# A change to a kernel

A Trainium2 kernel in raw Bass. Each change is traced through the code before it is run; then its result is given, and at the end why.

## The inputs

From the reference program:

~~~python
kernel_name = 'mk_dlrm_tower_d1_rec_r8_9862b5'
~~~

The reference program's inputs, by name, type and shape:

~~~text
dense_ctx: float32 [2048, 16]
ids: int32 [2048, 27]
tbl_0: float32 [125000, 128]
tbl_1: float32 [12500, 128]
tbl_2: float32 [12500, 128]
tbl_3: float32 [1250, 128]
tbl_4: float32 [1000, 128]
tbl_5: float32 [1000, 128]
tbl_6: float32 [12500, 128]
tbl_7: float32 [1000, 128]
tbl_8: float32 [12500, 128]
tbl_9: float32 [12500, 128]
tbl_10: float32 [1250, 128]
tbl_11: float32 [1000, 128]
tbl_12: float32 [1250, 128]
tbl_13: float32 [1000, 128]
tbl_14: float32 [1250, 128]
tbl_15: float32 [12500, 128]
tbl_16: float32 [1000, 128]
tbl_17: float32 [12500, 128]
tbl_18: float32 [1000, 128]
tbl_19: float32 [1250, 128]
tbl_20: float32 [1250, 128]
tbl_21: float32 [1000, 128]
tbl_22: float32 [1000, 128]
tbl_23: float32 [1000, 128]
tbl_24: float32 [1250, 128]
tbl_25: float32 [1000, 128]
tbl_26: float32 [1000, 128]
W_top1: float32 [367, 512]
b_top1: float32 [512]
W_top2: float32 [512, 256]
b_top2: float32 [256]
W_top3: float32 [256, 1]
~~~

## The kernel

This version passes the check below.

~~~python
import concourse.bass as bass
from concourse import mybir
from contextlib import ExitStack
BATCH = 2048
FEATURES = 27
TABLE_ROWS = [125000, 12500, 12500, 1250, 1000, 1000, 12500, 1000, 12500, 12500, 1250, 1000, 1250, 1000, 1250, 12500,
              1000, 12500, 1000, 1250, 1250, 1000, 1000, 1000, 1250, 1000, 1000]
DIM = 128
DENSE = 16
HIDDEN1 = 512
HIDDEN2 = 256
P = 128
N_LOOKUP = 10
LOOKUP_ROWS = min(TABLE_ROWS)
LOOKUP = [f for f in range(FEATURES) if TABLE_ROWS[f] == LOOKUP_ROWS][:N_LOOKUP]
GATHER = [f for f in range(FEATURES) if f not in LOOKUP]
PART_ROWS = 8
LOOKUP_PARTS = LOOKUP_ROWS // PART_ROWS
EVEN_PARTS = LOOKUP_PARTS // 16 * 16
TABLE_LOADS = 2 * 16
ORDER = GATHER + LOOKUP
CHUNK = 256
N_CHUNKS = BATCH // CHUNK
GROUP = 4
LANE = CHUNK // GROUP
HALVES = CHUNK // P
COLS = GROUP * FEATURES
HALF_LANE = LANE // HALVES
DIST = (FEATURES - 1) // 2
N_TILES = (9, 9, 8)
K_TILES = len(N_TILES)
PAIR_ROWS = N_TILES[0] * DIST
DENSE_ROWS = (P - PAIR_ROWS, DENSE - (P - PAIR_ROWS), 0)
K_ROWS = tuple(PAIR_ROWS + d for d in DENSE_ROWS)
SLOT_SIZES = (4, 4, 3, 3, 3)
SLOTS = [list(range(sum(SLOT_SIZES[:g]), sum(SLOT_SIZES[:g + 1]))) for g in range(len(SLOT_SIZES))]
N_GATHERS = HALVES * len(SLOTS)
T_PER_BANK = 4
N_GRAMS = LANE // T_PER_BANK
HALF_GRAMS = N_GRAMS // HALVES
GRAMS_EACH = N_GRAMS // 2
UNIT_ROWS = 2
UNITS_PER_TABLE = PART_ROWS // UNIT_ROWS
N_UNITS = N_LOOKUP * UNITS_PER_TABLE
UNIT_RING = 4
ID_PARTS = 5
TABLES_PER_PART = N_LOOKUP // ID_PARTS
UNITS_PER_PART = N_UNITS // ID_PARTS
LOOKUP_BANKS = 2
GATHER_BANKS = 2
STAGES = 4
TABLES_AHEAD = 2
LAYERS = ("layer1", "layer2", "layer3")
EARLY_UNITS = 12
SPLIT_AT = 0.5
LAYERS_AT = (0.66, 0.80, 0.92)
GRAMS_FROM, GRAMS_TO = 0.12, 0.56
def merged(*timed):
    return [event for at, event in sorted((pair for events in timed for pair in events), key=lambda pair: pair[0])]
def spread(events, first=0.0, end=1.0, offset=0.5):
    return [(first + (end - first) * (n + offset) / len(events), event) for n, event in enumerate(events)]
def grams_of(c, h):
    return [("gram", c, h * HALF_GRAMS + b) for b in range(HALF_GRAMS)]
def gathers_of(c, h):
    return [("gather", c, h * len(SLOTS) + g) for g in range(len(SLOTS))]
def first_order():
    return merged(spread([("unit", 0, u) for u in range(N_UNITS)]), spread(gathers_of(0, 0), 0.05, 0.75))
def half_order(c, h):
    if h == 0:
        return merged(spread([("unit", c, u) for u in range(EARLY_UNITS, N_UNITS)]), spread(gathers_of(c, 0), offset=0.6),
                      spread(grams_of(c - 1, 1), GRAMS_FROM, GRAMS_TO))
    events = [spread([("unit", c + 1, u) for u in range(EARLY_UNITS)]), spread(gathers_of(c, 1), offset=0.6),
              spread(grams_of(c, 0), GRAMS_FROM, GRAMS_TO)]
    if c > 0:
        events.append([(SPLIT_AT, ("split", c - 1, None))])
        events.append(list(zip(LAYERS_AT, [(layer, c - 1, None) for layer in LAYERS])))
    return merged(*events)
def last_order():
    c = N_CHUNKS - 1
    order = half_order(c, 0)
    order += merged(spread(gathers_of(c, 1), offset=0.9), spread(grams_of(c, 0), 0.0, 0.5))
    order.append(("split", c - 1, None))
    order += grams_of(c, 1)
    order += [(layer, c - 1, None) for layer in LAYERS]
    return order + [(part, c, None) for part in ("split",) + LAYERS]
def dlrm_tower(nc, dense_t, ids, lookup_ids, tables, w1, b1, w2, b2, w3, y_out):
    fp32, fp32r, i32 = mybir.dt.float32, mybir.dt.float32r, mybir.dt.int32
    ALU, ACT = mybir.AluOpType, mybir.ActivationFunctionType
    o1_tiles, o2_tiles = HIDDEN1 // P, HIDDEN2 // P
    LAYER_BANKS = 2
    TILES_PER_BANK = o1_tiles // LAYER_BANKS
    with ExitStack() as ctx:
        def sbuf(name, shape, dt=fp32):
            return ctx.enter_context(nc.sbuf_tensor(name, shape, dt))
        def psum(name):
            return ctx.enter_context(nc.psum_tensor(name, [P, 512], fp32))
        def semaphore(name):
            return ctx.enter_context(nc.semaphore(name))
        x_dram = nc.dram_tensor("gram_dram", [2, FEATURES, FEATURES, GROUP, LANE], fp32, kind="Internal").ap()
        identity = sbuf("identity", [P, P])
        index = [sbuf(f"index{p}", [P, HALVES, FEATURES], i32) for p in range(2)]
        rows = [sbuf(f"rows{g}", [P, len(SLOTS[g]) * DIM]) for g in range(len(SLOTS))]
        table_hi = sbuf("table_hi", [LOOKUP_PARTS, N_LOOKUP, PART_ROWS, DIM], fp32r)
        table_lo = sbuf("table_lo", [LOOKUP_PARTS, N_LOOKUP, PART_ROWS, DIM], fp32r)
        row_number_int = sbuf("row_number_int", [P, PART_ROWS], i32)
        row_number = sbuf("row_number", [P, PART_ROWS])
        ids_all = [sbuf(f"ids_all{part}", [P, TABLES_PER_PART, CHUNK], i32) for part in range(ID_PARTS)]
        one_hot = [sbuf(f"one_hot{i}", [LOOKUP_PARTS, UNIT_ROWS, CHUNK], fp32r) for i in range(UNIT_RING)]
        emb = [sbuf(f"emb{p}", [P, LANE, FEATURES, GROUP]) for p in range(2)]
        gram = sbuf("gram", [COLS, FEATURES, GROUP, HALF_LANE])
        z = sbuf("z", [P, K_TILES, CHUNK])
        z_hi = sbuf("z_hi", [P, K_TILES, CHUNK], fp32r)
        z_lo = sbuf("z_lo", [P, K_TILES, CHUNK], fp32r)
        w1_hi = sbuf("w1_hi", [P, K_TILES, HIDDEN1], fp32r)
        w1_lo = sbuf("w1_lo", [P, K_TILES, HIDDEN1], fp32r)
        STAGE_COLS = STAGES * PART_ROWS * DIM
        w1_flat = emb[1][:, :, :, :].rearrange("p t f s -> p (t f s)")[:, STAGE_COLS:STAGE_COLS + K_TILES * HIDDEN1]
        w1_sb = w1_flat.rearrange("p (k o) -> p k o", k=K_TILES)
        w2_sb = sbuf("w2_sb", [P, o1_tiles, HIDDEN2])
        w3_sb = sbuf("w3_sb", [P, o2_tiles])
        b1_sb = sbuf("b1_sb", [P, o1_tiles])
        b2_sb = sbuf("b2_sb", [P, o2_tiles])
        h1 = sbuf("h1", [P, o1_tiles, CHUNK])
        h2 = sbuf("h2", [P, o2_tiles, CHUNK])
        y_sb = sbuf("y_sb", [1, CHUNK])
        gather_ps = [psum(f"gather_ps{i}") for i in range(GATHER_BANKS)]
        lookup_ps = [psum(f"lookup_ps{i}")[:, 0:CHUNK] for i in range(LOOKUP_BANKS)]
        gram_ps = [psum(f"gram_ps{i}") for i in range(2)]
        layer_ps = [psum(f"layer_ps{i}") for i in range(LAYER_BANKS)]
        w1_in = semaphore("w1_in")
        weights_in = semaphore("weights_in")
        ident_zero = semaphore("ident_zero")
        consts_ready = semaphore("consts_ready")
        row_number_ready = semaphore("row_number_ready")
        stage_in = [semaphore(f"stage_in{i}") for i in range(STAGES)]
        table_hi_ready = semaphore("table_hi_ready")
        table_lo_ready = semaphore("table_lo_ready")
        index_ready = [semaphore(f"index_ready{p}") for p in range(2)]
        rows_in = [semaphore(f"rows_in{g}") for g in range(len(SLOTS))]
        transposed = semaphore("transposed")
        gather_out = semaphore("gather_out")
        ids_ready = [semaphore(f"ids_ready{part}") for part in range(ID_PARTS)]
        unit_ready = semaphore("unit_ready")
        unit_free = semaphore("unit_free")
        lookup_out = semaphore("lookup_out")
        gram_full = semaphore("gram_full")
        gram_out_act = semaphore("gram_out_act")
        gram_out_dve = semaphore("gram_out_dve")
        x_written = semaphore("x_written")
        z_ready = semaphore("z_ready")
        z_cleared = semaphore("z_cleared")
        z_hi_ready = semaphore("z_hi_ready")
        z_split = semaphore("z_split")
        w1_hi_ready = semaphore("w1_hi_ready")
        w1_split = semaphore("w1_split")
        l1_full = semaphore("l1_full")
        h1_ready = semaphore("h1_ready")
        l2_full = semaphore("l2_full")
        h2_ready = semaphore("h2_ready")
        l3_full = semaphore("l3_full")
        y_ready = semaphore("y_ready")
        y_stored = semaphore("y_stored")
        sp_passed = semaphore("sp_passed")
        pool_passed = semaphore("pool_passed")
        act_passed = semaphore("act_passed")
        ROWS_FREE = len(SLOTS)
        GATHER_FREE = GATHER_BANKS
        LOOKUP_FREE = LOOKUP_BANKS
        GRAM_FREE = 1
        DMA_FREE = 16
        SPLIT_FREE = 1
        W1_EVEN = PAIR_ROWS // 16 * 16 - 16
        W1_LOADS = 2 * 16 * K_TILES
        WEIGHT_LOADS = 16 * 4
        X_WRITES = 16 * GROUP
        Z_READS = 16 * (K_TILES + 3)
        def settle(engine):
            passed = {nc.sync: sp_passed, nc.gpsimd: pool_passed, nc.scalar: act_passed}
            engine.sem_inc(passed[engine], 1)
        def copy_grams(copy, b, done):
            src = gram_ps[b % 2][0:COLS, 0:T_PER_BANK * COLS].rearrange("m (t n s) -> m n s t", s=GROUP, n=FEATURES)
            t = b % HALF_GRAMS * T_PER_BANK
            copy(gram[:, :, :, t:t + T_PER_BANK], src).then_inc(done, 1)
        def stage(i):
            flat = emb[1][:, :, :, :].rearrange("p t f s -> p (t f s)")
            return flat[0:LOOKUP_PARTS, i * PART_ROWS * DIM:(i + 1) * PART_ROWS * DIM]
        loop_order = [event for c in (1, 2) for h in range(HALVES) for event in half_order(c, h)]
        block = ctx.enter_context(nc.Block())
        @block.sync
        def _(sp):
            sp.sem_inc(x_written, DMA_FREE)
            sp.sem_inc(z_ready, DMA_FREE)
            def load_index(c, p):
                src = ids[bass.ds(c * CHUNK, CHUNK), :].rearrange("(h p) f -> p h f", p=P)
                sp.dma_start(index[p][:, :, :], src).then_inc(index_ready[p], 16)
            def load_ids(c, part):
                src = lookup_ids[part * TABLES_PER_PART:(part + 1) * TABLES_PER_PART, bass.ds(c * CHUNK, CHUNK)]
                sp.dma_start(ids_all[part][:, :, :], src.partition_broadcast(P)).then_inc(ids_ready[part], 16)
            def load_table(k):
                src = tables[LOOKUP[k]].rearrange("(p r) d -> p (r d)", r=PART_ROWS)
                for part in (slice(0, EVEN_PARTS), slice(EVEN_PARTS, LOOKUP_PARTS)):
                    sp.dma_start(stage(k % STAGES)[part, :], src[part, :]).then_inc(stage_in[k % STAGES], 16)
            def prefetch_ids(c, part):
                sp.wait_ge(unit_ready, (c - 1) * N_UNITS + (part + 1) * UNITS_PER_PART)
                settle(sp)
                load_ids(c, part)
            def prefetch_index(c, p):
                sp.wait_ge(transposed, (c - 1) * N_GATHERS + ROWS_FREE)
                settle(sp)
                load_index(c, p)
            def load_dense(c):
                sp.wait_ge(z_split, c + SPLIT_FREE)
                settle(sp)
                sp.dma_start(z[PAIR_ROWS:K_ROWS[0], 0, :],
                             dense_t[0:DENSE_ROWS[0], bass.ds(c * CHUNK, CHUNK)]).then_inc(z_ready, 16)
                sp.dma_start(z[PAIR_ROWS:K_ROWS[1], 1, :],
                             dense_t[DENSE_ROWS[0]:DENSE, bass.ds(c * CHUNK, CHUNK)]).then_inc(z_ready, 16)
            def store_grams(c, p, h):
                sp.wait_ge(gram_out_act, c * GRAMS_EACH + (h + 1) * GRAMS_EACH // HALVES + GRAM_FREE)
                sp.wait_ge(gram_out_dve, c * GRAMS_EACH + (h + 1) * GRAMS_EACH // HALVES + GRAM_FREE)
                settle(sp)
                t_half = slice(h * HALF_LANE, (h + 1) * HALF_LANE)
                for s in range(GROUP):
                    sp.dma_start(x_dram[p, :, :, s, t_half], gram[s:COLS:GROUP, :, s, :]).then_inc(x_written, 16)
            def load_pairs(c, p):
                sp.wait_ge(x_written, (c + 1) * HALVES * X_WRITES + DMA_FREE)
                settle(sp)
                diagonal, base = (FEATURES + 1) * CHUNK, p * FEATURES * FEATURES * CHUNK
                for k in range(K_TILES):
                    src = bass.AP(x_dram.tensor, base + sum(N_TILES[:k]) * diagonal + CHUNK,
                                  [[diagonal, N_TILES[k]], [CHUNK, DIST], [1, CHUNK]])
                    sp.dma_start(z[0:N_TILES[k] * DIST, k, :], src).then_inc(z_ready, 16)
                src = bass.AP(x_dram.tensor, base + (DIST + 1) * CHUNK, [[diagonal, DIST], [1, CHUNK]])
                sp.dma_start(z[N_TILES[2] * DIST:PAIR_ROWS, 2, :], src).then_inc(z_ready, 16)
            load_index(0, 0)
            load_table(0)
            load_ids(0, 0)
            load_table(1)
            k0 = 0
            for k in range(K_TILES):
                for part in (slice(0, W1_EVEN), slice(W1_EVEN, K_ROWS[k])):
                    sp.dma_start(w1_sb[part, k, :], w1[k0 + part.start:k0 + part.stop, :]).then_inc(w1_in, 16)
                k0 += K_ROWS[k]
            for k in range(2, STAGES):
                load_table(k)
                load_ids(0, k - 1)
            load_index(1, 1)
            for k in range(STAGES, N_LOOKUP):
                sp.wait_ge(table_hi_ready, k - STAGES + 1)
                sp.wait_ge(table_lo_ready, k - STAGES + 1)
                load_table(k)
                if k - 1 < ID_PARTS:
                    load_ids(0, k - 1)
            for part in range(ID_PARTS):
                prefetch_ids(1, part)
            sp.dma_start(w2_sb[:, :, :], w2.rearrange("(k p) o -> p k o", p=P)).then_inc(weights_in, 16)
            sp.dma_start(w3_sb[:, :], w3).then_inc(weights_in, 16)
            sp.dma_start(b1_sb[:, :], b1).then_inc(weights_in, 16)
            sp.dma_start(b2_sb[:, :], b2).then_inc(weights_in, 16)
            store_grams(0, 0, 0)
            sp.wait_ge(z_cleared, 1)
            def step(c, p):
                prefetch_index(c + 1, 1 - p)
                for part in range(ID_PARTS // 2):
                    prefetch_ids(c + 1, part)
                store_grams(c - 1, 1 - p, 1)
                load_dense(c - 1)
                load_pairs(c - 1, 1 - p)
                for part in range(ID_PARTS // 2, ID_PARTS):
                    prefetch_ids(c + 1, part)
                sp.wait_ge(z_ready, (c - 1) * Z_READS + DMA_FREE)
                store_grams(c, p, 0)
            with sp.Fori(0, N_CHUNKS // 2 - 1) as i:
                step(i * 2 + 1, 1)
                step(i * 2 + 2, 0)
            last = N_CHUNKS - 1
            store_grams(last - 1, 0, 1)
            load_dense(last - 1)
            load_pairs(last - 1, 0)
            sp.wait_ge(z_ready, (last - 1) * Z_READS + DMA_FREE)
            for h in range(HALVES):
                store_grams(last, 1, h)
            load_dense(last)
            load_pairs(last, 1)
            sp.wait_ge(y_stored, 16 * N_CHUNKS + DMA_FREE)
        @block.gpsimd
        def _(pool):
            def gathers(c, p, use):
                pool.wait_ge(index_ready[p], (use + 1) * 16)
                settle(pool)
                for k in range(N_GATHERS):
                    h, g = divmod(k, len(SLOTS))
                    pool.wait_ge(transposed, c * N_GATHERS + k + 1)
                    settle(pool)
                    for j, n in enumerate(SLOTS[g]):
                        f = ORDER[n]
                        pool.indirect_dma_start(
                            rows[g][:, j * DIM:(j + 1) * DIM], None, tables[f],
                            bass.IndirectOffsetOnAxis(index[p][:, h, f:f + 1], 0)).then_inc(rows_in[g], 16)
            nc.gpsimd.iota(row_number_int[:, :], [[1, PART_ROWS]], base=0, channel_multiplier=PART_ROWS
                           ).then_inc(consts_ready, 1)
            nc.gpsimd.memset(identity[:, :], 0.0).then_inc(ident_zero, 1)
            pool.wait_ge(ident_zero, 1)
            nc.gpsimd.affine_select(out=identity[:, :], in_=identity[:, :], compare_op=ALU.not_equal, fill=1.0,
                                    base=0, pattern=[[-1, P]], channel_multiplier=1).then_inc(consts_ready, 1)
            with pool.Fori(0, N_CHUNKS // 2) as i:
                gathers(i * 2, 0, i)
                gathers(i * 2 + 1, 1, i)
        @block.tensor
        def _(pe):
            pe.sem_inc(transposed, ROWS_FREE)
            pe.sem_inc(unit_free, UNIT_RING)
            pe.sem_inc(l1_full, LAYER_BANKS)
            def gather(c, k):
                g = k % len(SLOTS)
                pe.wait_ge(rows_in[g], (c * HALVES + k // len(SLOTS) + 1) * 16 * len(SLOTS[g]))
                pe.wait_ge(gather_out, c * N_GATHERS + k + 1)
                for j in range(len(SLOTS[g])):
                    last = nc.tensor.transpose(gather_ps[k % GATHER_BANKS][:, j * P:(j + 1) * P],
                                               rows[g][:, j * DIM:(j + 1) * DIM], identity[:, :])
                last.then_inc(transposed, 1)
            def lookup_unit(c, u):
                k, part = divmod(u, UNITS_PER_TABLE)
                if part == 0:
                    pe.wait_ge(lookup_out, c * N_LOOKUP + k + 1)
                pe.wait_ge(unit_ready, c * N_UNITS + u + 1)
                for r in range(UNIT_ROWS):
                    row = part * UNIT_ROWS + r
                    for table in (table_hi, table_lo):
                        last = nc.tensor.matmul(lookup_ps[k % LOOKUP_BANKS], table[:, k, row, :],
                                                one_hot[u % UNIT_RING][:, r, :],
                                                start=(row == 0 and table is table_hi),
                                                stop=(row == PART_ROWS - 1 and table is table_lo))
                last.then_inc(unit_free, 1)
            def gram_bank(c, p, b):
                if b % HALF_GRAMS == 0:
                    h = b // HALF_GRAMS
                    pe.wait_ge(gather_out, (c * HALVES + h + 1) * len(SLOTS) + GATHER_FREE)
                    pe.wait_ge(lookup_out, (c + 1) * N_LOOKUP + LOOKUP_FREE)
                pe.wait_ge(gram_out_dve if b % 2 else gram_out_act, c * GRAMS_EACH + b // 2 + 1)
                for t in range(T_PER_BANK):
                    group = emb[p][:, b * T_PER_BANK + t, :, :].rearrange("d f s -> d (f s)")
                    last = nc.tensor.matmul(gram_ps[b % 2][0:COLS, t * COLS:(t + 1) * COLS], group, group,
                                            start=True, stop=True)
                last.then_inc(gram_full, 1)
            def layer1(c):
                pe.wait_ge(z_split, c + 1 + SPLIT_FREE)
                pe.wait_ge(y_ready, c + 1)
                for bank in range(LAYER_BANKS):
                    for j in range(TILES_PER_BANK):
                        o = bank * TILES_PER_BANK + j
                        halves = ((w1_hi, z_hi), (w1_hi, z_lo), (w1_lo, z_hi))
                        products = [(k, w_half, z_half) for k in range(K_TILES) for w_half, z_half in halves]
                        for n, (k, w_half, z_half) in enumerate(products):
                            last = nc.tensor.matmul(layer_ps[bank][:, j * CHUNK:(j + 1) * CHUNK],
                                                    w_half[0:K_ROWS[k], k, o * P:(o + 1) * P],
                                                    z_half[0:K_ROWS[k], k, :],
                                                    start=(n == 0), stop=(n == len(products) - 1))
                    last.then_inc(l1_full, 1)
            def layer2(c):
                for o in range(o2_tiles):
                    for k in range(o1_tiles):
                        if o == 0 and k % TILES_PER_BANK == 0:
                            pe.wait_ge(h1_ready, c * LAYER_BANKS + k // TILES_PER_BANK + 1)
                        last = nc.tensor.matmul(layer_ps[o][:, 0:CHUNK], w2_sb[:, k, o * P:(o + 1) * P], h1[:, k, :],
                                                start=(k == 0), stop=(k == o1_tiles - 1))
                    last.then_inc(l2_full, 1)
            def layer3(c):
                for k in range(o2_tiles):
                    pe.wait_ge(h2_ready, c * o2_tiles + k + 1)
                    last = nc.tensor.matmul(layer_ps[0][0:1, 0:CHUNK], w3_sb[:, k:k + 1], h2[:, k, :],
                                            start=(k == 0), stop=(k == o2_tiles - 1))
                last.then_inc(l3_full, 1)
            def run(c0, p0, order):
                for what, c, k in order:
                    if what == "gram":
                        gram_bank(c0 + c, (p0 + c) % 2, k)
                    elif what == "gather":
                        gather(c0 + c, k)
                    elif what == "unit":
                        lookup_unit(c0 + c, k)
                    elif what == "layer1":
                        layer1(c0 + c)
                    elif what == "layer2":
                        layer2(c0 + c)
                    elif what == "layer3":
                        layer3(c0 + c)
            pe.wait_ge(consts_ready, 2)
            for what, c, k in first_order():
                if what == "gather":
                    gather(c, k)
                else:
                    if c == 0 and k % UNITS_PER_TABLE == 0:
                        pe.wait_ge(table_hi_ready, k // UNITS_PER_TABLE + 1)
                        pe.wait_ge(table_lo_ready, k // UNITS_PER_TABLE + 1)
                    lookup_unit(c, k)
            run(0, 0, half_order(0, 1))
            pe.wait_ge(weights_in, WEIGHT_LOADS)
            pe.wait_ge(w1_split, 1)
            with pe.Fori(0, N_CHUNKS // 2 - 1) as i:
                run(i * 2, 0, loop_order)
            run(0, 0, last_order())
        @block.scalar
        def _(act):
            act.sem_inc(gather_out, GATHER_FREE)
            act.sem_inc(lookup_out, LOOKUP_FREE)
            act.sem_inc(gram_out_act, GRAM_FREE)
            act.sem_inc(y_ready, 1)
            act.sem_inc(y_stored, DMA_FREE)
            def copy_gather(c, p, k):
                h, g = divmod(k, len(SLOTS))
                n0, n = SLOTS[g][0], len(SLOTS[g])
                act.wait_ge(transposed, c * N_GATHERS + k + 1 + ROWS_FREE)
                dst = emb[p][:, h * HALF_LANE:(h + 1) * HALF_LANE, n0:n0 + n, :].rearrange("d t f s -> d f t s")
                src = gather_ps[k % GATHER_BANKS][:, 0:n * P].rearrange("d (f t s) -> d f t s", f=n, s=GROUP)
                nc.scalar.activation(dst, src, ACT.Copy).then_inc(gather_out, 1)
            def copy_lookup(c, p, k):
                act.wait_ge(unit_free, c * N_UNITS + (k + 1) * UNITS_PER_TABLE + UNIT_RING)
                src = lookup_ps[k % LOOKUP_BANKS].rearrange("d (t s) -> d t s", s=GROUP)
                nc.scalar.activation(emb[p][:, :, len(GATHER) + k, :], src, ACT.Copy).then_inc(lookup_out, 1)
            def relu1(c):
                for bank in range(LAYER_BANKS):
                    act.wait_ge(l1_full, (c + 1) * LAYER_BANKS + bank + 1)
                    for j in range(TILES_PER_BANK):
                        o = bank * TILES_PER_BANK + j
                        last = nc.scalar.activation(h1[:, o, :], layer_ps[bank][:, j * CHUNK:(j + 1) * CHUNK],
                                                    ACT.Relu, bias=b1_sb[:, o:o + 1])
                    last.then_inc(h1_ready, 1)
            def relu2(c):
                for o in range(o2_tiles):
                    act.wait_ge(l2_full, c * o2_tiles + o + 1)
                    nc.scalar.activation(h2[:, o, :], layer_ps[o][:, 0:CHUNK], ACT.Relu, bias=b2_sb[:, o:o + 1]
                                         ).then_inc(h2_ready, 1)
            def copy_y(c):
                act.wait_ge(l3_full, c + 1)
                act.wait_ge(y_stored, c * 16 + DMA_FREE)
                nc.scalar.activation(y_sb[:, :], layer_ps[0][0:1, 0:CHUNK], ACT.Copy).then_inc(y_ready, 1)
                act.wait_ge(y_ready, c + 2)
                settle(act)
                act.dma_start(y_out[bass.ds(c * CHUNK, CHUNK), :].rearrange("b o -> o b"),
                              y_sb[:, :]).then_inc(y_stored, 16)
            def run(c0, p0, order):
                for what, c, k in order:
                    if what == "gram":
                        if k % HALF_GRAMS == 0:
                            act.wait_ge(x_written, ((c0 + c) * HALVES + k // HALF_GRAMS) * X_WRITES + DMA_FREE)
                        if k % 2 == 0:
                            act.wait_ge(gram_full, (c0 + c) * N_GRAMS + k + 1)
                            copy_grams(nc.scalar.copy, k, gram_out_act)
                    elif what == "gather":
                        copy_gather(c0 + c, (p0 + c) % 2, k)
                    elif what == "unit":
                        if k % UNITS_PER_TABLE == UNITS_PER_TABLE - 1:
                            copy_lookup(c0 + c, (p0 + c) % 2, k // UNITS_PER_TABLE)
                    elif what == "layer1":
                        relu1(c0 + c)
                    elif what == "layer2":
                        relu2(c0 + c)
                    elif what == "layer3":
                        copy_y(c0 + c)
            def table_high(k):
                act.wait_ge(stage_in[k % STAGES], (k // STAGES + 1) * TABLE_LOADS)
                nc.scalar.activation(table_hi[:, k, :, :].rearrange("p r d -> p (r d)"), stage(k % STAGES), ACT.Copy
                                     ).then_inc(table_hi_ready, 1)
            for n in range(TABLES_AHEAD):
                table_high(n)
            act.wait_ge(w1_in, W1_LOADS)
            for k in range(K_TILES):
                last = nc.scalar.activation(w1_hi[0:K_ROWS[k], k, :], w1_sb[0:K_ROWS[k], k, :], ACT.Copy)
            last.then_inc(w1_hi_ready, 1)
            for what, c, k in first_order():
                table, part = divmod(k, UNITS_PER_TABLE)
                if what == "gather":
                    copy_gather(c, c, k)
                elif part == UNITS_PER_TABLE - 1:
                    if table + TABLES_AHEAD < N_LOOKUP:
                        table_high(table + TABLES_AHEAD)
                    copy_lookup(c, c, table)
            act.wait_ge(table_lo_ready, N_LOOKUP)
            act.wait_ge(w1_split, 1)
            run(0, 0, half_order(0, 1))
            act.wait_ge(weights_in, WEIGHT_LOADS)
            with act.Fori(0, N_CHUNKS // 2 - 1) as i:
                run(i * 2, 0, loop_order)
            run(0, 0, last_order())
        @block.vector
        def _(dve):
            dve.sem_inc(gram_out_dve, GRAM_FREE)
            dve.sem_inc(z_split, SPLIT_FREE)
            def make_unit(c, u):
                k, part = divmod(u, UNITS_PER_TABLE)
                if u % UNITS_PER_PART == 0:
                    dve.wait_ge(ids_ready[u // UNITS_PER_PART], (c + 1) * 16)
                dve.wait_ge(unit_free, c * N_UNITS + u + 1)
                table_ids = ids_all[u // UNITS_PER_PART][0:LOOKUP_PARTS, k % TABLES_PER_PART, :]
                for r in range(UNIT_ROWS):
                    row = part * UNIT_ROWS + r
                    last = nc.vector.tensor_scalar(one_hot[u % UNIT_RING][:, r, :], table_ids,
                                                   row_number[0:LOOKUP_PARTS, row:row + 1], None, ALU.is_equal)
                last.then_inc(unit_ready, 1)
            def table_low(k):
                dve.wait_ge(table_hi_ready, k + 1)
                nc.vector.tensor_tensor(table_lo[:, k, :, :].rearrange("p r d -> p (r d)"), stage(k % STAGES),
                                        table_hi[:, k, :, :].rearrange("p r d -> p (r d)").bitcast(fp32),
                                        ALU.subtract).then_inc(table_lo_ready, 1)
            def split_z(c):
                dve.wait_ge(z_ready, (c + 1) * Z_READS + DMA_FREE)
                dve.wait_ge(l1_full, (c + 1) * LAYER_BANKS)
                nc.vector.tensor_copy(z_hi[:, :, :], z[:, :, :]).then_inc(z_hi_ready, 1)
                dve.wait_ge(z_hi_ready, c + 1)
                nc.vector.tensor_tensor(z_lo[:, :, :], z[:, :, :], z_hi[:, :, :].bitcast(fp32), ALU.subtract
                                        ).then_inc(z_split, 1)
            def run(c0, order, end=None):
                for what, c, k in order:
                    if what == "gram":
                        if k % HALF_GRAMS == 0:
                            dve.wait_ge(x_written, ((c0 + c) * HALVES + k // HALF_GRAMS) * X_WRITES + DMA_FREE)
                        if k % 2 == 1:
                            dve.wait_ge(gram_full, (c0 + c) * N_GRAMS + k + 1)
                            copy_grams(nc.vector.tensor_copy, k, gram_out_dve)
                    elif what == "unit":
                        ahead, u = divmod(k + UNIT_RING, N_UNITS)
                        if end is None or (c + ahead) * N_UNITS + u < end:
                            make_unit(c0 + c + ahead, u)
                    elif what == "split":
                        split_z(c0 + c)
            nc.vector.memset(z[:, :, :], 0.0).then_inc(z_cleared, 1)
            dve.wait_ge(consts_ready, 1)
            nc.vector.tensor_copy(row_number[:, :], row_number_int[:, :]).then_inc(row_number_ready, 1)
            dve.wait_ge(row_number_ready, 1)
            for k in range(N_LOOKUP):
                if k == TABLES_AHEAD:
                    dve.wait_ge(w1_hi_ready, 1)
                    for n in range(K_TILES):
                        last = nc.vector.tensor_tensor(w1_lo[0:K_ROWS[n], n, :], w1_sb[0:K_ROWS[n], n, :],
                                                       w1_hi[0:K_ROWS[n], n, :].bitcast(fp32), ALU.subtract)
                    last.then_inc(w1_split, 1)
                table_low(k)
                for u in range(k * UNITS_PER_TABLE, (k + 1) * UNITS_PER_TABLE):
                    make_unit(0, u)
            for u in range(UNIT_RING):
                make_unit(1, u)
            run(0, half_order(0, 1))
            with dve.Fori(0, N_CHUNKS // 2 - 1) as i:
                run(i * 2, loop_order)
            run(0, last_order(), N_CHUNKS * N_UNITS)
def layer1_row_order():
    order, dense = [], FEATURES * (FEATURES - 1) // 2
    for k in range(K_TILES):
        n0 = sum(N_TILES[:k])
        elements = [n * (FEATURES + 1) + d for n in range(n0, n0 + N_TILES[k]) for d in range(1, DIST + 1)]
        if k == 2:
            elements += [n * (FEATURES + 1) + DIST + 1 for n in range(DIST)]
        for m, n in (divmod(e, FEATURES) for e in elements):
            hi, lo = max(ORDER[n], ORDER[m]), min(ORDER[n], ORDER[m])
            order.append(hi * (hi - 1) // 2 + lo)
        order += list(range(dense, dense + DENSE_ROWS[k]))
        dense += DENSE_ROWS[k]
    return order
def kernel(**inputs):
    import numpy as np
    import concourse.bacc as bacc
    from concourse.bass_utils import run_bass_kernel_spmd
    def columns(v):
        return np.ascontiguousarray(np.asarray(v).reshape(-1, P).T)
    ids = (np.asarray(inputs["ids"]).reshape(N_CHUNKS, GROUP, LANE, FEATURES).transpose(0, 2, 1, 3)
           .reshape(BATCH, FEATURES))
    nc = bacc.Bacc("TRN2", target_bir_lowering=False, num_devices=1, dynamic_dma_scratch_size=8192)
    arrays = {
        "dense_t": np.ascontiguousarray(np.asarray(inputs["dense_ctx"]).T),
        "ids": np.ascontiguousarray(ids),
        "lookup_ids": np.ascontiguousarray(ids.T[LOOKUP]),
        "w1": np.ascontiguousarray(np.asarray(inputs["W_top1"])[layer1_row_order()]),
        "b1": columns(inputs["b_top1"]),
        "w2": np.asarray(inputs["W_top2"]),
        "b2": columns(inputs["b_top2"]),
        "w3": columns(inputs["W_top3"]),
    }
    for f in range(FEATURES):
        arrays[f"tbl_{f}"] = np.asarray(inputs[f"tbl_{f}"])
    aps = {k: nc.dram_tensor(k, v.shape, mybir.dt.from_np(v.dtype), kind="ExternalInput").ap()
           for k, v in arrays.items()}
    y = nc.dram_tensor("y", (BATCH, 1), mybir.dt.float32, kind="ExternalOutput").ap()
    dlrm_tower(nc, aps["dense_t"], aps["ids"], aps["lookup_ids"], [aps[f"tbl_{f}"] for f in range(FEATURES)],
               aps["w1"], aps["b1"], aps["w2"], aps["b2"], aps["w3"], y)
    result = run_bass_kernel_spmd(nc, [arrays], core_ids=[0])
    return result.results[0]["y"]
~~~

## The check

Each version is built for the chip and then run in the instruction-level simulator with its race detector on. The run must end, and the outputs must be finite and agree with the reference within bounds. A version can fail by a data race, a semaphore race, a deadlock, NaN or inf, wrong values, a read of memory that it has not written, or a refusal by the build. The simulator fills memory that was never written with NaN and refuses most reads of bytes that still belong to an earlier tile.

## Change 1, to the kernel above

~~~diff
--- before.py
+++ after.py
@@ -46,15 +46,15 @@
 ID_PARTS = 5
 TABLES_PER_PART = N_LOOKUP // ID_PARTS
 UNITS_PER_PART = N_UNITS // ID_PARTS
+LATE_PART = 4
 LOOKUP_BANKS = 2
 GATHER_BANKS = 2
 STAGES = 4
 TABLES_AHEAD = 2
-LAYERS = ("layer1", "layer2", "layer3")
-EARLY_UNITS = 12
-SPLIT_AT = 0.5
-LAYERS_AT = (0.66, 0.80, 0.92)
-GRAMS_FROM, GRAMS_TO = 0.12, 0.56
+LAYERS = ("split", "layer1", "layer2", "layer3")
+EARLY_UNITS = 24
+GRAMS_FROM, GRAMS_TO = 0.08, 0.94
+LAYERS_AT = (0.40, 0.62, 0.78, 0.90)
 def merged(*timed):
     return [event for at, event in sorted((pair for events in timed for pair in events), key=lambda pair: pair[0])]
 def spread(events, first=0.0, end=1.0, offset=0.5):
@@ -66,23 +66,20 @@
 def first_order():
     return merged(spread([("unit", 0, u) for u in range(N_UNITS)]), spread(gathers_of(0, 0), 0.05, 0.75))
 def half_order(c, h):
-    if h == 0:
-        return merged(spread([("unit", c, u) for u in range(EARLY_UNITS, N_UNITS)]), spread(gathers_of(c, 0), offset=0.6),
-                      spread(grams_of(c - 1, 1), GRAMS_FROM, GRAMS_TO))
-    events = [spread([("unit", c + 1, u) for u in range(EARLY_UNITS)]), spread(gathers_of(c, 1), offset=0.6),
-              spread(grams_of(c, 0), GRAMS_FROM, GRAMS_TO)]
-    if c > 0:
-        events.append([(SPLIT_AT, ("split", c - 1, None))])
-        events.append(list(zip(LAYERS_AT, [(layer, c - 1, None) for layer in LAYERS])))
+    if h == 1:
+        return merged(spread([("unit", c + 1, u) for u in range(EARLY_UNITS)]), spread(gathers_of(c, 1), offset=0.6),
+                      spread(grams_of(c, 0), GRAMS_FROM, GRAMS_TO))
+    events = [spread([("unit", c, u) for u in range(EARLY_UNITS, N_UNITS)]), spread(gathers_of(c, 0), offset=0.6),
+              spread(grams_of(c - 1, 1), GRAMS_FROM, GRAMS_TO)]
+    if c > 1:
+        events.append([(at, (layer, c - 2, None)) for at, layer in zip(LAYERS_AT, LAYERS)])
     return merged(*events)
 def last_order():
     c = N_CHUNKS - 1
-    order = half_order(c, 0)
-    order += merged(spread(gathers_of(c, 1), offset=0.9), spread(grams_of(c, 0), 0.0, 0.5))
-    order.append(("split", c - 1, None))
+    order = merged(spread(gathers_of(c, 1), offset=0.9), spread(grams_of(c, 0), 0.0, 0.4),
+                   spread([(layer, c - 1, None) for layer in LAYERS], 0.4, 0.8))
     order += grams_of(c, 1)
-    order += [(layer, c - 1, None) for layer in LAYERS]
-    return order + [(part, c, None) for part in ("split",) + LAYERS]
+    return order + [(layer, c, None) for layer in LAYERS]
 def dlrm_tower(nc, dense_t, ids, lookup_ids, tables, w1, b1, w2, b2, w3, y_out):
     fp32, fp32r, i32 = mybir.dt.float32, mybir.dt.float32r, mybir.dt.int32
     ALU, ACT = mybir.AluOpType, mybir.ActivationFunctionType
@@ -107,7 +104,7 @@
         ids_all = [sbuf(f"ids_all{part}", [P, TABLES_PER_PART, CHUNK], i32) for part in range(ID_PARTS)]
         one_hot = [sbuf(f"one_hot{i}", [LOOKUP_PARTS, UNIT_ROWS, CHUNK], fp32r) for i in range(UNIT_RING)]
         emb = [sbuf(f"emb{p}", [P, LANE, FEATURES, GROUP]) for p in range(2)]
-        gram = sbuf("gram", [COLS, FEATURES, GROUP, HALF_LANE])
+        gram = [sbuf(f"gram{h}", [COLS, FEATURES, GROUP, HALF_LANE]) for h in range(HALVES)]
         z = sbuf("z", [P, K_TILES, CHUNK])
         z_hi = sbuf("z_hi", [P, K_TILES, CHUNK], fp32r)
         z_lo = sbuf("z_lo", [P, K_TILES, CHUNK], fp32r)
@@ -120,9 +117,11 @@
         w3_sb = sbuf("w3_sb", [P, o2_tiles])
         b1_sb = sbuf("b1_sb", [P, o1_tiles])
         b2_sb = sbuf("b2_sb", [P, o2_tiles])
-        h1 = sbuf("h1", [P, o1_tiles, CHUNK])
-        h2 = sbuf("h2", [P, o2_tiles, CHUNK])
-        y_sb = sbuf("y_sb", [1, CHUNK])
+        h1_rest = sbuf("h1_rest", [P, o1_tiles - K_TILES, CHUNK])
+        h1 = [z[:, k, :] for k in range(K_TILES)] + [h1_rest[:, k, :] for k in range(o1_tiles - K_TILES)]
+        h2_first = sbuf("h2_first", [P, CHUNK])
+        h2 = [h2_first[:, :], h1[0]]
+        y_sb = h1_rest[0:1, 0, :]
         gather_ps = [psum(f"gather_ps{i}") for i in range(GATHER_BANKS)]
         lookup_ps = [psum(f"lookup_ps{i}")[:, 0:CHUNK] for i in range(LOOKUP_BANKS)]
         gram_ps = [psum(f"gram_ps{i}") for i in range(2)]
@@ -168,7 +167,8 @@
         LOOKUP_FREE = LOOKUP_BANKS
         GRAM_FREE = 1
         DMA_FREE = 16
-        SPLIT_FREE = 1
+        L1_FREE = LAYER_BANKS
+        L3_FREE = 1
         W1_EVEN = PAIR_ROWS // 16 * 16 - 16
         W1_LOADS = 2 * 16 * K_TILES
         WEIGHT_LOADS = 16 * 4
@@ -179,23 +179,24 @@
             engine.sem_inc(passed[engine], 1)
         def copy_grams(copy, b, done):
             src = gram_ps[b % 2][0:COLS, 0:T_PER_BANK * COLS].rearrange("m (t n s) -> m n s t", s=GROUP, n=FEATURES)
-            t = b % HALF_GRAMS * T_PER_BANK
-            copy(gram[:, :, :, t:t + T_PER_BANK], src).then_inc(done, 1)
+            h, t = b // HALF_GRAMS, b % HALF_GRAMS * T_PER_BANK
+            copy(gram[h][:, :, :, t:t + T_PER_BANK], src).then_inc(done, 1)
         def stage(i):
             flat = emb[1][:, :, :, :].rearrange("p t f s -> p (t f s)")
             return flat[0:LOOKUP_PARTS, i * PART_ROWS * DIM:(i + 1) * PART_ROWS * DIM]
-        loop_order = [event for c in (1, 2) for h in range(HALVES) for event in half_order(c, h)]
+        first_steps = half_order(0, 1) + half_order(1, 0)
+        loop_steps = [event for c in (1, 2) for event in half_order(c, 1) + half_order(c + 1, 0)]
         block = ctx.enter_context(nc.Block())
         @block.sync
         def _(sp):
             sp.sem_inc(x_written, DMA_FREE)
             sp.sem_inc(z_ready, DMA_FREE)
             def load_index(c, p):
-                src = ids[bass.ds(c * CHUNK, CHUNK), :].rearrange("(h p) f -> p h f", p=P)
-                sp.dma_start(index[p][:, :, :], src).then_inc(index_ready[p], 16)
+                sp.dma_start(index[p][:, :, :].rearrange("p h f -> p (h f)"), ids[bass.ds(c * P, P), :]).then_inc(index_ready[p], 16)
             def load_ids(c, part):
-                src = lookup_ids[part * TABLES_PER_PART:(part + 1) * TABLES_PER_PART, bass.ds(c * CHUNK, CHUNK)]
-                sp.dma_start(ids_all[part][:, :, :], src.partition_broadcast(P)).then_inc(ids_ready[part], 16)
+                src = lookup_ids[bass.ds(c, 1), part, :].rearrange("c b -> (c b)")
+                sp.dma_start(ids_all[part][:, :, :].rearrange("p k b -> p (k b)"), src.partition_broadcast(P)
+                             ).then_inc(ids_ready[part], 16)
             def load_table(k):
                 src = tables[LOOKUP[k]].rearrange("(p r) d -> p (r d)", r=PART_ROWS)
                 for part in (slice(0, EVEN_PARTS), slice(EVEN_PARTS, LOOKUP_PARTS)):
@@ -209,7 +210,7 @@
                 settle(sp)
                 load_index(c, p)
             def load_dense(c):
-                sp.wait_ge(z_split, c + SPLIT_FREE)
+                sp.wait_ge(l3_full, c + L3_FREE)
                 settle(sp)
                 sp.dma_start(z[PAIR_ROWS:K_ROWS[0], 0, :],
                              dense_t[0:DENSE_ROWS[0], bass.ds(c * CHUNK, CHUNK)]).then_inc(z_ready, 16)
@@ -221,7 +222,7 @@
                 settle(sp)
                 t_half = slice(h * HALF_LANE, (h + 1) * HALF_LANE)
                 for s in range(GROUP):
-                    sp.dma_start(x_dram[p, :, :, s, t_half], gram[s:COLS:GROUP, :, s, :]).then_inc(x_written, 16)
+                    sp.dma_start(x_dram[p, :, :, s, t_half], gram[h][s:COLS:GROUP, :, s, :]).then_inc(x_written, 16)
             def load_pairs(c, p):
                 sp.wait_ge(x_written, (c + 1) * HALVES * X_WRITES + DMA_FREE)
                 settle(sp)
@@ -257,19 +258,22 @@
             sp.dma_start(w3_sb[:, :], w3).then_inc(weights_in, 16)
             sp.dma_start(b1_sb[:, :], b1).then_inc(weights_in, 16)
             sp.dma_start(b2_sb[:, :], b2).then_inc(weights_in, 16)
-            store_grams(0, 0, 0)
             sp.wait_ge(z_cleared, 1)
+            def next_chunk(c, p):
+                prefetch_index(c + 2, p)
+                for part in range(LATE_PART - 1):
+                    prefetch_ids(c + 2, part)
+                store_grams(c, p, 0)
+                prefetch_ids(c + 2, LATE_PART - 1)
             def step(c, p):
-                prefetch_index(c + 1, 1 - p)
-                for part in range(ID_PARTS // 2):
+                store_grams(c - 1, 1 - p, 1)
+                for part in range(LATE_PART, ID_PARTS):
                     prefetch_ids(c + 1, part)
-                store_grams(c - 1, 1 - p, 1)
                 load_dense(c - 1)
                 load_pairs(c - 1, 1 - p)
-                for part in range(ID_PARTS // 2, ID_PARTS):
-                    prefetch_ids(c + 1, part)
                 sp.wait_ge(z_ready, (c - 1) * Z_READS + DMA_FREE)
-                store_grams(c, p, 0)
+                next_chunk(c, p)
+            next_chunk(0, 0)
             with sp.Fori(0, N_CHUNKS // 2 - 1) as i:
                 step(i * 2 + 1, 1)
                 step(i * 2 + 2, 0)
@@ -310,7 +314,8 @@
         def _(pe):
             pe.sem_inc(transposed, ROWS_FREE)
             pe.sem_inc(unit_free, UNIT_RING)
-            pe.sem_inc(l1_full, LAYER_BANKS)
+            pe.sem_inc(l1_full, L1_FREE)
+            pe.sem_inc(l3_full, L3_FREE)
             def gather(c, k):
                 g = k % len(SLOTS)
                 pe.wait_ge(rows_in[g], (c * HALVES + k // len(SLOTS) + 1) * 16 * len(SLOTS[g]))
@@ -344,7 +349,7 @@
                                             start=True, stop=True)
                 last.then_inc(gram_full, 1)
             def layer1(c):
-                pe.wait_ge(z_split, c + 1 + SPLIT_FREE)
+                pe.wait_ge(z_split, c + 1)
                 pe.wait_ge(y_ready, c + 1)
                 for bank in range(LAYER_BANKS):
                     for j in range(TILES_PER_BANK):
@@ -362,13 +367,13 @@
                     for k in range(o1_tiles):
                         if o == 0 and k % TILES_PER_BANK == 0:
                             pe.wait_ge(h1_ready, c * LAYER_BANKS + k // TILES_PER_BANK + 1)
-                        last = nc.tensor.matmul(layer_ps[o][:, 0:CHUNK], w2_sb[:, k, o * P:(o + 1) * P], h1[:, k, :],
+                        last = nc.tensor.matmul(layer_ps[o][:, 0:CHUNK], w2_sb[:, k, o * P:(o + 1) * P], h1[k],
                                                 start=(k == 0), stop=(k == o1_tiles - 1))
                     last.then_inc(l2_full, 1)
             def layer3(c):
                 for k in range(o2_tiles):
                     pe.wait_ge(h2_ready, c * o2_tiles + k + 1)
-                    last = nc.tensor.matmul(layer_ps[0][0:1, 0:CHUNK], w3_sb[:, k:k + 1], h2[:, k, :],
+                    last = nc.tensor.matmul(layer_ps[0][0:1, 0:CHUNK], w3_sb[:, k:k + 1], h2[k],
                                             start=(k == 0), stop=(k == o2_tiles - 1))
                 last.then_inc(l3_full, 1)
             def run(c0, p0, order):
@@ -394,11 +399,11 @@
                         pe.wait_ge(table_hi_ready, k // UNITS_PER_TABLE + 1)
                         pe.wait_ge(table_lo_ready, k // UNITS_PER_TABLE + 1)
                     lookup_unit(c, k)
-            run(0, 0, half_order(0, 1))
+            run(0, 0, first_steps)
             pe.wait_ge(weights_in, WEIGHT_LOADS)
             pe.wait_ge(w1_split, 1)
             with pe.Fori(0, N_CHUNKS // 2 - 1) as i:
-                run(i * 2, 0, loop_order)
+                run(i * 2, 0, loop_steps)
             run(0, 0, last_order())
         @block.scalar
         def _(act):
@@ -419,31 +424,32 @@
                 src = lookup_ps[k % LOOKUP_BANKS].rearrange("d (t s) -> d t s", s=GROUP)
                 nc.scalar.activation(emb[p][:, :, len(GATHER) + k, :], src, ACT.Copy).then_inc(lookup_out, 1)
             def relu1(c):
+                act.wait_ge(y_stored, c * 16 + DMA_FREE)
                 for bank in range(LAYER_BANKS):
-                    act.wait_ge(l1_full, (c + 1) * LAYER_BANKS + bank + 1)
+                    act.wait_ge(l1_full, c * LAYER_BANKS + bank + 1 + L1_FREE)
                     for j in range(TILES_PER_BANK):
                         o = bank * TILES_PER_BANK + j
-                        last = nc.scalar.activation(h1[:, o, :], layer_ps[bank][:, j * CHUNK:(j + 1) * CHUNK],
+                        last = nc.scalar.activation(h1[o], layer_ps[bank][:, j * CHUNK:(j + 1) * CHUNK],
                                                     ACT.Relu, bias=b1_sb[:, o:o + 1])
                     last.then_inc(h1_ready, 1)
             def relu2(c):
                 for o in range(o2_tiles):
                     act.wait_ge(l2_full, c * o2_tiles + o + 1)
-                    nc.scalar.activation(h2[:, o, :], layer_ps[o][:, 0:CHUNK], ACT.Relu, bias=b2_sb[:, o:o + 1]
+                    nc.scalar.activation(h2[o], layer_ps[o][:, 0:CHUNK], ACT.Relu, bias=b2_sb[:, o:o + 1]
                                          ).then_inc(h2_ready, 1)
             def copy_y(c):
-                act.wait_ge(l3_full, c + 1)
-                act.wait_ge(y_stored, c * 16 + DMA_FREE)
-                nc.scalar.activation(y_sb[:, :], layer_ps[0][0:1, 0:CHUNK], ACT.Copy).then_inc(y_ready, 1)
+                act.wait_ge(l3_full, c + 1 + L3_FREE)
+                nc.scalar.activation(y_sb, layer_ps[0][0:1, 0:CHUNK], ACT.Copy).then_inc(y_ready, 1)
                 act.wait_ge(y_ready, c + 2)
                 settle(act)
                 act.dma_start(y_out[bass.ds(c * CHUNK, CHUNK), :].rearrange("b o -> o b"),
-                              y_sb[:, :]).then_inc(y_stored, 16)
+                              y_sb).then_inc(y_stored, 16)
             def run(c0, p0, order):
                 for what, c, k in order:
                     if what == "gram":
-                        if k % HALF_GRAMS == 0:
-                            act.wait_ge(x_written, ((c0 + c) * HALVES + k // HALF_GRAMS) * X_WRITES + DMA_FREE)
+                        if k % HALF_GRAMS == 0 and c > 0:
+                            stores = (c0 + (c - 1)) * HALVES + k // HALF_GRAMS + 1
+                            act.wait_ge(x_written, stores * X_WRITES + DMA_FREE)
                         if k % 2 == 0:
                             act.wait_ge(gram_full, (c0 + c) * N_GRAMS + k + 1)
                             copy_grams(nc.scalar.copy, k, gram_out_act)
@@ -478,15 +484,14 @@
                     copy_lookup(c, c, table)
             act.wait_ge(table_lo_ready, N_LOOKUP)
             act.wait_ge(w1_split, 1)
-            run(0, 0, half_order(0, 1))
+            run(0, 0, first_steps)
             act.wait_ge(weights_in, WEIGHT_LOADS)
             with act.Fori(0, N_CHUNKS // 2 - 1) as i:
-                run(i * 2, 0, loop_order)
+                run(i * 2, 0, loop_steps)
             run(0, 0, last_order())
         @block.vector
         def _(dve):
             dve.sem_inc(gram_out_dve, GRAM_FREE)
-            dve.sem_inc(z_split, SPLIT_FREE)
             def make_unit(c, u):
                 k, part = divmod(u, UNITS_PER_TABLE)
                 if u % UNITS_PER_PART == 0:
@@ -505,7 +510,7 @@
                                         ALU.subtract).then_inc(table_lo_ready, 1)
             def split_z(c):
                 dve.wait_ge(z_ready, (c + 1) * Z_READS + DMA_FREE)
-                dve.wait_ge(l1_full, (c + 1) * LAYER_BANKS)
+                dve.wait_ge(l1_full, c * LAYER_BANKS + L1_FREE)
                 nc.vector.tensor_copy(z_hi[:, :, :], z[:, :, :]).then_inc(z_hi_ready, 1)
                 dve.wait_ge(z_hi_ready, c + 1)
                 nc.vector.tensor_tensor(z_lo[:, :, :], z[:, :, :], z_hi[:, :, :].bitcast(fp32), ALU.subtract
@@ -513,8 +518,9 @@
             def run(c0, order, end=None):
                 for what, c, k in order:
                     if what == "gram":
-                        if k % HALF_GRAMS == 0:
-                            dve.wait_ge(x_written, ((c0 + c) * HALVES + k // HALF_GRAMS) * X_WRITES + DMA_FREE)
+                        if k % HALF_GRAMS == 0 and c > 0:
+                            stores = (c0 + (c - 1)) * HALVES + k // HALF_GRAMS + 1
+                            dve.wait_ge(x_written, stores * X_WRITES + DMA_FREE)
                         if k % 2 == 1:
                             dve.wait_ge(gram_full, (c0 + c) * N_GRAMS + k + 1)
                             copy_grams(nc.vector.tensor_copy, k, gram_out_dve)
@@ -540,9 +546,9 @@
                     make_unit(0, u)
             for u in range(UNIT_RING):
                 make_unit(1, u)
-            run(0, half_order(0, 1))
+            run(0, first_steps)
             with dve.Fori(0, N_CHUNKS // 2 - 1) as i:
-                run(i * 2, loop_order)
+                run(i * 2, loop_steps)
             run(0, last_order(), N_CHUNKS * N_UNITS)
 def layer1_row_order():
     order, dense = [], FEATURES * (FEATURES - 1) // 2
@@ -564,12 +570,15 @@
     def columns(v):
         return np.ascontiguousarray(np.asarray(v).reshape(-1, P).T)
     ids = (np.asarray(inputs["ids"]).reshape(N_CHUNKS, GROUP, LANE, FEATURES).transpose(0, 2, 1, 3)
-           .reshape(BATCH, FEATURES))
+           .reshape(N_CHUNKS, CHUNK, FEATURES))
+    ids = np.concatenate([ids, ids[:1]])
     nc = bacc.Bacc("TRN2", target_bir_lowering=False, num_devices=1, dynamic_dma_scratch_size=8192)
     arrays = {
         "dense_t": np.ascontiguousarray(np.asarray(inputs["dense_ctx"]).T),
-        "ids": np.ascontiguousarray(ids),
-        "lookup_ids": np.ascontiguousarray(ids.T[LOOKUP]),
+        "ids": np.ascontiguousarray(ids.reshape(N_CHUNKS + 1, HALVES, P, FEATURES).transpose(0, 2, 1, 3)
+                                    .reshape((N_CHUNKS + 1) * P, HALVES * FEATURES)),
+        "lookup_ids": np.ascontiguousarray(ids[:, :, LOOKUP].transpose(0, 2, 1)
+                                           .reshape(N_CHUNKS + 1, ID_PARTS, TABLES_PER_PART * CHUNK)),
         "w1": np.ascontiguousarray(np.asarray(inputs["W_top1"])[layer1_row_order()]),
         "b1": columns(inputs["b_top1"]),
         "w2": np.asarray(inputs["W_top2"]),
~~~

### Trace

1. The diff in order.
 - Constants: `LATE_PART = 4`, `EARLY_UNITS = 24`, and `LAYERS` now holds "split".
 - Orders: the layers of chunk c-2 move into `half_order(c, 0)`; `last_order` is rebuilt.
 - `gram` becomes two buffers, one per half.
 - `h1[0..2]` are views of `z`, `h2[1]` is `h1[0]`, and `y_sb` lies in `h1_rest`.
 - `L1_FREE` and `L3_FREE` replace `SPLIT_FREE`; `l3_full` starts at 1.
 - `load_index` and `load_ids` take new host layouts with a ninth chunk.
 - `load_dense` waits on `l3_full`. `store_grams` reads `gram[h]`.
 - SP is reordered into `next_chunk` and `step`.
 - `relu1` gains a `y_stored` wait; `copy_y` loses its own.
 - Both gram copiers wait on `x_written` for `(c-1)*HALVES + h + 1` stores, and only when the event's c > 0.
 - `first_steps` and `loop_steps` replace the old runs.

2. Space, in bytes per partition: identity 512, index 432, rows 8704, tables 81920, row numbers 64, ids 10240, one_hot 8192, emb 55296, gram 27648, z with its halves 9216, w1 halves 12288, w2 4096, small weights 32, `h1_rest` and `h2_first` 2048. The sum is 220688. The Trainium skill gives 224 KiB active, 229376; minus the 8192 requested as scratch that is 221184. About 496 bytes remain, enough for roughly 80 bytes if small tiles are rounded to 32. It fits by this sum.

3. Coverage. Units: chunk 0 in `first_order`, chunk 1 in `first_steps` (24+16), chunks 2 to 7 in three loop trips. VectorE runs four units ahead, so the last trip makes units 0..3 of chunk 8. These need `ids_ready[0] >= 144`; `step(6,0)` calls `next_chunk`, which loads ids of chunk 8, and the host appended `ids[:1]`. `unit_free` reaches 4+320 = 324, and the largest wait is 324. The index load for chunk 8 covers rows 1024..1151 of 1152. In bounds.

4. Layouts. `index[p]` flattened is [128, 54]; the host array is transposed to (chunk, p, h, f), so half h of partition p gets id h*128+p as before. `lookup_ids` is (9, 5, 512), two tables of 256 per part. These agree.

5. Does a z alias get overwritten too early? `relu1(c)` writes `z[:, 0..2]` after `l1_full`, which follows `pe.wait_ge(z_split, c + 1)`, so both split instructions have read z. `relu2` writes `h2[1]` = `h1[0]` after `l2_full >= 2c+2`, when both output tiles of layer2 have read it. `load_dense(c)` waits `l3_full >= c+1`: the initial 1 plus c finished layer3 calls. The chain covers every reader and writer of z in chunk c-1. The first load follows `sp.wait_ge(z_cleared, 1)`. Rows beyond `K_ROWS` hold zeros or finite relu values, and layer1 does not read them.

6. `y_sb` in `h1_rest`: `relu1(c)` waits `y_stored >= 16c+16`, all c earlier stores. `copy_y(c)` waits `l3_full >= c+2`, after layer2 has read `h1[3]`. PSUM reuse in layer1 still has `y_ready >= c+1`; layer2 and layer3 keep `h1_ready` and `h2_ready`. Ordered.

7. Can SP deadlock? `next_chunk(0,0)` waits `transposed >= 15`, met by the gathers of `half_order(0,1)`; these need only index 0 and ids of chunk 1, loaded earlier. ids(2,0..2) wait `unit_ready >= 64`, and VectorE makes chunk 1 up to unit 27 in that half. ids(2,3) and ids(2,4) wait 72 and 80, reached in `half_order(1,0)`, whose run-ahead into chunk 2 needs only ids(2,0). A middle trip: `load_dense(1)` waits `l3_full >= 2`, from layer3(0) in `half_order(2,0)`, whose split needs `load_pairs(0)`, already issued. The end: `load_dense(7)` waits 8, given by layer3(6), placed before the layers of chunk 7. No cycle appears.

8. emb reuse: units of chunk c+1 write `emb[(c+1)%2]` in `half_order(c,1)`; grams(c-1,1), the last readers, precede in `half_order(c,0)` on TensorE, and `copy_lookup` waits for a later matmul through `unit_free`. The Trainium skill says MATMULs complete in program order, which closes this.

9. Now `x_written`. Store index is 2c+h, worth 64. Two gram buffers permit copying half 1 while half 0 is still being stored. Is each `x_written` wait answered by a unique set of DMAs? Take gram(c+1,1): it waits for 2c+2 stores. The next store, (c+1,0), is issued after `load_pairs(c)` has waited for exactly those 2c+2. Unique.

10. Take gram(c+1,0): it waits for 2c+1 stores. At c = 0 that is `1*64 + 16 = 80`: 16 from `sp.sem_inc`, and 64 meant to come from store(0,0). SP then issues `prefetch_ids(2, 3)` and `store_grams(0, 0, 1)`. That store waits only on `gram_out_act` and `gram_out_dve` at 9. Do copies of gram(0,1) wait for store(0,0)? The wait is guarded by `c > 0`, and here c = 0, so no. SP's first wait on `x_written` is in `load_pairs(0)`, after both stores are issued.

11. So eight DMAs on one semaphore may be in flight while ScalarE and VectorE wait for 80. Increments from store(0,1) can fill in for missing ones of store(0,0). Does the SP queue order them? The Trainium skill states that completion is not FIFO per issuing engine, and warns of two in-flight DMAs sharing one semaphore. The queue does not close it.

12. The same in a middle trip, c = 3: gram(3,1) copies wait for (2*2+1+1) = 6 stores, indices 0..5; store(3,0) is index 6 and nothing waits for it before store(3,1) is issued. gram(4,0) then waits for 7 with index 7 possibly in flight. The old code had each half's copies wait for all earlier stores, so only one set was ever in flight. That ordering went with the single buffer.

13. The consequence is that `copy_grams` may overwrite `gram[0]` while store(c,0) still reads it. In usual timing store(c,0) finishes half a step earlier, so values would probably come out right; the ambiguous wait is the earlier defect.

14. Forecast: space, aliasing, layouts and order hold. The fault is the `x_written` wait for 2c+1 stores, which increments of store(c,1) can meet, first at gram(1,0) with value 80. A detector that treats DMA completions as unordered should report a semaphore race there; the data race on `gram[0]` is its consequence. The remaining doubt is whether the detector orders DMAs of one queue.

Verdict before the run: it fails with a semaphore race (chance of passing: 25 in 100).

### Result

The version failed with a semaphore race.

~~~text
SemaphoreRace: DVE (I-3567) waits for semaphore $131 x_written >= 80, which can be met by SP (I-134) (incremented it to 32), SP (I-135) (incremented it to 48), SP (I-136) (incremented it to 64), SP (I-137) (incremented it to 80) and also by SP (I-155) (incremented it to 96), SP (I-156) (incremented it to 112), SP (I-157) (incremented it to 128), SP (I-158) (incremented it to 144): on hardware the wait may pass after either.
~~~

## Trying a fix

Steps 10 and 11 found this. SP I-134 to I-137 are `store_grams(0, 0, 0)`, bringing `x_written` from 16 to 80; I-155 to I-158 are `store_grams(0, 0, 1)`, up to 144. DVE I-3567 waits for 80 before gram(1,0). One semaphore per half separates them.

~~~diff
--- before.py
+++ after.py
@@ -146,5 +146,5 @@
         gram_out_act = semaphore("gram_out_act")
         gram_out_dve = semaphore("gram_out_dve")
-        x_written = semaphore("x_written")
+        x_written = [semaphore(f"x_written{h}") for h in range(HALVES)]
         z_ready = semaphore("z_ready")
         z_cleared = semaphore("z_cleared")
@@ -190,5 +190,6 @@
         @block.sync
         def _(sp):
-            sp.sem_inc(x_written, DMA_FREE)
+            for h in range(HALVES):
+                sp.sem_inc(x_written[h], DMA_FREE)
             sp.sem_inc(z_ready, DMA_FREE)
             def load_index(c, p):
@@ -223,7 +224,8 @@
                 t_half = slice(h * HALF_LANE, (h + 1) * HALF_LANE)
                 for s in range(GROUP):
-                    sp.dma_start(x_dram[p, :, :, s, t_half], gram[h][s:COLS:GROUP, :, s, :]).then_inc(x_written, 16)
+                    sp.dma_start(x_dram[p, :, :, s, t_half], gram[h][s:COLS:GROUP, :, s, :]).then_inc(x_written[h], 16)
             def load_pairs(c, p):
-                sp.wait_ge(x_written, (c + 1) * HALVES * X_WRITES + DMA_FREE)
+                for h in range(HALVES):
+                    sp.wait_ge(x_written[h], (c + 1) * X_WRITES + DMA_FREE)
                 settle(sp)
                 diagonal, base = (FEATURES + 1) * CHUNK, p * FEATURES * FEATURES * CHUNK
@@ -449,6 +451,5 @@
                     if what == "gram":
                         if k % HALF_GRAMS == 0 and c > 0:
-                            stores = (c0 + (c - 1)) * HALVES + k // HALF_GRAMS + 1
-                            act.wait_ge(x_written, stores * X_WRITES + DMA_FREE)
+                            act.wait_ge(x_written[k // HALF_GRAMS], (c0 + c) * X_WRITES + DMA_FREE)
                         if k % 2 == 0:
                             act.wait_ge(gram_full, (c0 + c) * N_GRAMS + k + 1)
@@ -520,6 +521,5 @@
                     if what == "gram":
                         if k % HALF_GRAMS == 0 and c > 0:
-                            stores = (c0 + (c - 1)) * HALVES + k // HALF_GRAMS + 1
-                            dve.wait_ge(x_written, stores * X_WRITES + DMA_FREE)
+                            dve.wait_ge(x_written[k // HALF_GRAMS], (c0 + c) * X_WRITES + DMA_FREE)
                         if k % 2 == 1:
                             dve.wait_ge(gram_full, (c0 + c) * N_GRAMS + k + 1)
~~~

Before gram(c,h), c earlier stores of that half give `c * 64 + 16`. The next store of the half follows both copiers' waits through `gram_out_act` and `gram_out_dve`, and SP's wait in `load_pairs`, so no uncounted increment can stand in. The patch adds one semaphore and no SBUF. The remaining risk is a fault hidden so far in the aliases of `z` or the reordered prefetches; steps 5 to 8 hold, so a pass is likely. Chance of passing: 87 in 100.

The patched version failed with a semaphore race.

~~~text
SemaphoreRace: The program ends on core 0 but no engine of the core is ordered after these semaphore increments. Wait for each on core 0 before the program ends (a plain Pool drain also waits for Pool's own DMAs):
  semaphore $121 ids_ready1: SP (I-349) (incremented it to 144)
  semaphore $122 ids_ready2: SP (I-358) (incremented it to 144)
  semaphore $123 ids_ready3: SP (I-378) (incremented it to 144)
~~~

### A second try, on top of the first

The first fault is gone: no `x_written` wait is named, and one that it hid now shows. The last loop trip runs `step(6, 0)`, whose `next_chunk` loads index and ids parts 0 to 3 of chunk 8. Each `ids_ready` then reaches 9 * 16 = 144. VectorE runs four units ahead, so it waits for 144 on part 0 only; I-349, I-358 and I-378 belong to parts 1 to 3, and nothing waits for them. The change set this off by prefetching `c + 2` in `next_chunk`, against `c + 1` before. A repair can wait for these loads before the program ends. The end of SP is the one place outside the loop where all are issued. The chunk 8 index load, bringing `index_ready[0]` to 5 * 16 = 80, has no direct wait either and gets one.

~~~diff
--- before.py
+++ after.py
@@ -289,4 +289,7 @@
             load_dense(last)
             load_pairs(last, 1)
+            sp.wait_ge(index_ready[0], 16 * (N_CHUNKS // 2 + 1))
+            for part in range(LATE_PART):
+                sp.wait_ge(ids_ready[part], 16 * (N_CHUNKS + 1))
             sp.wait_ge(y_stored, 16 * N_CHUNKS + DMA_FREE)
         @block.gpsimd
~~~

The waits come after every load they count, and 144 and 80 are the final values, so they are exact and cannot deadlock. `ids_ready[4]` ends at 128, which VectorE waits for in chunk 7, so it stays outside the new loop. SBUF and the order of work are untouched. The doubt left is another increment without a wait, or wrong values from the `z` aliases or the host layouts, both of which recount correctly. Chance of passing: 93 in 100.

The patched version passed the check.

The pass confirms that both faults are gone; it was not run on a chip. The patch cures them and keeps the stores of both halves overlapping, but SP now waits at the end for loads of chunk 8 that mostly nothing reads. The message did not name `index_ready[0]`, so the runs do not show that its wait was needed. "The end of SP is the one place outside the loop" is false: any SP line after the loop would do. "steps 5 to 8 hold" overlooks a slip in step 7.

## Why change 1 failed

By the Trainium skill's DMA page, DMAs in flight on one semaphore can fill each other's count. The single `gram` had kept one set in flight. With k = 9 for 27 partitions, four store DMAs raise 28 at once; a chip could thus overwrite `gram[0]` while store(0,0) reads it; not run.

The check also requires every DMA's increment to be ordered before the end; prefetches had stopped at chunk 7, whose loads are all awaited.

The trace in hindsight. Steps 10 and 11 decided the first fault, and they hold. The doubt in step 14 is settled for these stores: their order on SP's queue did not keep the detector from reporting the race.

Step 3 shows that ids of chunk 8 are loaded and in bounds, but asks only who needs `ids_ready[0]`. It leaves open who waits for parts 1 to 3, which is the second fault.

Step 7 is false in "A middle trip: `load_dense(1)`": step(2,0) belongs to the first of the three trips, i = 0. Its value 2 stands.

Step 13's "would probably come out right" is a guess about timing. The race on `gram[0]` that it names cannot occur in the patched version, where the copies wait on `x_written[0]`.

To carry over. When one buffer becomes two and a wait is relaxed by one store, check whether DMA sets for both buffers can be in flight on the same semaphore, and whether the later set can meet the earlier set's threshold. When a prefetch reaches one chunk further, check that before the program ends some engine is ordered after the increments of each of its last loads, by a wait for them or through another wait.
